# A change to a kernel

A Trainium2 kernel in raw Bass. Each change is traced through the code before it is run; then its result is given, and at the end why.

## The inputs

From the reference program:

~~~python
kernel_name = 'mk_gnn_resnorm_d1_gnn_r8_f559d2'
_drawn_inputs = setup_inputs
def setup_inputs(seed: int=0):
    np.random.seed(seed)
    _w = jnp.asarray
    def _rec_inputs():
        import jax
        import jax.numpy as jnp
        _gk = jax.random.key(seed)
        x = -0.0009044 + 1 * jax.random.normal(jax.random.fold_in(_gk, 1), (12500, 32), jnp.float32)
        src = jax.random.randint(jax.random.fold_in(_gk, 2), (200000,), 0, 12500, jnp.int32)
        dst = jnp.minimum((12500 * jax.random.uniform(jax.random.fold_in(_gk, 3), (200000,)) ** 2.0).astype(jnp.int32), 99999)
        _o = jnp.argsort(dst, stable=True)
        src = src[_o]
        dst = dst[_o]
        edge_type_86 = jax.random.randint(jax.random.fold_in(_gk, 12), (200000,), 0, 86, jnp.int32)
        return (x, src, dst, edge_type_86)
    x, src, dst, edge_type_86 = _rec_inputs()
    def _L0_gnn_setup():
        import jax, jax.numpy as jnp
        import numpy as np
        N_NODES = 6250
        N_EDGES = 100000
        INP_DIM = 32
        OUT_DIM = 32
        ATTN_DIM = 32
        NUM_RELS = 86
        NUM_BASES = 16
        GAMMA = 0.0
        key = jax.random.key(seed)
        ks = jax.random.split(key, 12)
        return {'h': jax.random.normal(ks[0], (N_NODES, INP_DIM), jnp.float32), 'weight': jax.random.normal(ks[1], (NUM_BASES, INP_DIM, OUT_DIM), jnp.float32), 'w_comp': jax.random.normal(ks[2], (NUM_RELS, NUM_BASES), jnp.float32), 'self_loop_weight': jax.random.normal(ks[3], (INP_DIM, OUT_DIM), jnp.float32), 'A1_w': jax.random.normal(ks[4], (ATTN_DIM, INP_DIM), jnp.float32), 'A1_b': jax.random.normal(ks[5], (ATTN_DIM,), jnp.float32), 'A2_w': jax.random.normal(ks[6], (ATTN_DIM, INP_DIM), jnp.float32), 'A2_b': jax.random.normal(ks[7], (ATTN_DIM,), jnp.float32), 'rel_emb': jax.random.normal(ks[8], (NUM_RELS, ATTN_DIM), jnp.float32), 'src': jax.random.randint(ks[9], (N_EDGES,), 0, N_NODES, jnp.int32), 'dst': jax.random.randint(ks[10], (N_EDGES,), 0, N_NODES, jnp.int32), 'etype': jax.random.randint(ks[11], (N_EDGES,), 0, NUM_RELS, jnp.int32)}
    _L0_gnn_all = _L0_gnn_setup()
    _L0_gnn_in = {k: v for k, v in _L0_gnn_all.items() if k in ('weight', 'w_comp', 'self_loop_weight', 'A1_w', 'A1_b', 'A2_w', 'A2_b', 'rel_emb')}
    del _L0_gnn_all
    return {'x': x, 'src': src, 'dst': dst, 'edge_type_86': edge_type_86, 'L0_gnn_weight': _L0_gnn_in['weight'], 'L0_gnn_w_comp': _L0_gnn_in['w_comp'], 'L0_gnn_self_loop_weight': _L0_gnn_in['self_loop_weight'], 'L0_gnn_A1_w': _L0_gnn_in['A1_w'], 'L0_gnn_A1_b': _L0_gnn_in['A1_b'], 'L0_gnn_A2_w': _L0_gnn_in['A2_w'], 'L0_gnn_A2_b': _L0_gnn_in['A2_b'], 'L0_gnn_rel_emb': _L0_gnn_in['rel_emb']}
def setup_inputs(seed=0):
    import zlib
    import numpy as np
    out = dict(_drawn_inputs(seed))
    spreads = {}
    factors = {}
    for name, (base, spread) in spreads.items():
        noise = np.random.default_rng([zlib.crc32(name.encode()), seed]).standard_normal(out[name].shape)
        drawn = base * np.exp(spread * noise) if base else spread * noise
        out[name] = jnp.asarray(drawn.astype(out[name].dtype))
    for name, factor in factors.items():
        out[name] = (out[name] * factor).astype(out[name].dtype)
    return out
~~~

## The kernel

This version passes the check below. Parts that the changes do not touch are left out, as marked.

~~~python
from contextlib import ExitStack
import concourse.bass as bass
from concourse import mybir
F32 = mybir.dt.float32
BF16 = mybir.dt.bfloat16
I32 = mybir.dt.int32
ALU = mybir.AluOpType
ACT = mybir.ActivationFunctionType
AX_X = mybir.AxisListType.X
def build(nc, x, src, dst, etype, weight, w_comp, w_self, a1_w, a1_b, a2_w, a2_b, rel_emb, out):
    P = 128
    N, D = x.shape
    E = src.shape[0]
    R, NB = w_comp.shape
    D1 = D + 1
    CK = NB + D1
    UW = (NB + 1) * D
    HALF = UW // 2
    KB = NB * D // P
    ROWS = N + P
    SCALE = float(D) ** -0.5
    EPS = 1e-5
    HP = 32
# ... lines 24 to 31 stand in the diff
    PT = NT // NPIECE
    FC = 6
    HC = FC // 2
# ... lines 35 to 41 stand in the diff
    ENDG = NG - TURNS * SLOTS
    EP = NG // GPP
    EW = GPP * GE
    EFULL = E // EW
    EREST = E - EFULL * EW
    EQ = 64
    NHALF = -(-E // HE)
    FAR = -1
    NOREL = R
    GC = 125
    GN = E // GC
# ... lines 53 to 59 stand in the diff
    z_dram = nc.dram_tensor("z_rows", (ROWS, UW), F32).ap()
    meta_dram = nc.dram_tensor("edge_meta", (NG, 2, P, HC * 2), I32).ap()
    row_dram = nc.dram_tensor("edge_window_row", (NG, GE), BF16).ap()
    typ_dram = nc.dram_tensor("edge_relation", (NG, GE), BF16).ap()
    with ExitStack() as ctx:
        def sb(name, shape, dt):
            return ctx.enter_context(nc.sbuf_tensor(name, shape, dt))
        def psum(name, shape, dt):
            return ctx.enter_context(nc.psum_tensor(name, shape, dt))
        def sem(name):
            return ctx.enter_context(nc.semaphore(name))
        ident = sb("ident", [P, P], F32)
# ... lines 72 to 74 left out
        iota_p = sb("iota_p", [P, 1], F32)
# ... lines 76 to 78 left out
        ones = sb("ones", [P, 1], F32)
        zero = sb("zero", [P, 2 * UW], F32)
        xr = sb("xr", [NPART, NT * D], F32)
        a1 = sb("a1", [D, D1], F32)
# ... lines 83 to 92 stand in the diff
        qf = sb("qf", [NPART, NT * D1], F32)
        qr = sb("qr", [NPART, NT * D1], F32)
        q3_flat = sb("q3", [NPART, NT * 3 * D1], BF16)
# ... lines 96 to 105 stand in the diff
        f_s = sb("f_s", [P, 2, FC, WIN], F32)
        f_u = sb("f_u", [P, 2 * FC * UW], F32)
        f_prod = sb("f_prod", [P, FC, D1], F32)
        f_sc = sb("f_sc", [P, 2, FC], F32)
        f_th = sb("f_th", [P, 2, FC], F32)
        f_w = sb("f_w", [P, 2, FC, NB + 1], F32)
        f_zs = sb("f_zs", [P, UW], F32)
        f_zts = sb("f_zts", [P, KB + 1, P], F32)
        acc = sb("acc", [P, ROWS], F32)
        accT = acc[HP:HP + D, :]
# ... lines 116 to 131 stand in the diff
        g_x = sb("g_x", [GC, D1], F32)
        g_q = sb("g_q", [GC, 3 * D1], BF16)
        g_rel = sb("g_rel", [GC, 3 * CK], BF16)
        g_v = sb("g_v", [GC, D1], F32)
        g_c = sb("g_c", [GC, CK], F32)
        g_sc = sb("g_sc", [GC, 4], F32)
        g_w = sb("g_w", [GC, NB + 1], F32)
# ... lines 139 to 144 left out
        g_zrow = f_u[0:GC, 3 * UW:4 * UW]
        y = qf[:, 0:NT * D].rearrange("p (t d) -> p t d", d=D)
        y2 = qr[:, 0:NT * D].rearrange("p (t d) -> p t d", d=D)
        mean = sb("mean", [NPART, NT], F32)
        var = sb("var", [NPART, NT], F32)
        ps = [psum(f"ps{i}", [P, 512], F32) for i in range(8)]
        z_ps = [ps[0:2], ps[2:4]]
        s_ps = [[bank[:, HALF:HALF + HC * WIN // 2].bitcast(BF16).rearrange("p (c n) -> p c n", c=HC) for bank in z] for z in z_ps]
# ... lines 153 to 162 stand in the diff
        w_loaded = sem("w_loaded")
        x_loaded = sem("x_loaded")
        pool_const = sem("pool_const")
        const = sem("const")
        small_mm = sem("small_mm")
        small_copied = sem("small_copied")
        xT_turned = sem("xT_turned")
        xT_copied = sem("xT_copied")
        q_made = sem("q_made")
        q_copied = sem("q_copied")
        split = sem("split")
        q_part = sem("q_part")
        q_rest = sem("q_rest")
        tables = sem("tables")
        acc_clear = sem("acc_clear")
        meta_loaded = [sem(f"meta_loaded{k}") for k in range(SLOTS)]
        rows_loaded = [sem(f"rows_loaded{k}") for k in range(SLOTS)]
        gathered = [sem(f"gathered{k}") for k in range(SLOTS)]
        sp_turn = sem("sp_turn")
        pool_turn = sem("pool_turn")
        onehots = sem("onehots")
# ... lines 184 to 191 left out
        u_ready = sem("u_ready")
# ... lines 193 to 216 left out
        std_ready = sem("std_ready")
        var_ready = sem("var_ready")
        out_ready = sem("out_ready")
        centred = sem("centred")
# ... lines 221 to 246 stand in the diff
            general = sp.value_load(flag[0:1, 0:1], min_val=0, max_val=2 * E)
            sp.wait_ge(e_stored, 48)
            def load_meta(g, k):
                sp.dma_start(f_meta[:, k].rearrange("p (h c) m -> p h (c m)", h=2), meta_dram[bass.ds(g, 1)].rearrange("a h p m -> (a p) h m")).then_inc(meta_loaded[k], 16)
            def load_rows(g, k):
                sp.dma_start(f_row[:, k, :], row_dram[bass.ds(g, 1), :].broadcast_to([P, GE])).then_inc(rows_loaded[k], 16)
                sp.dma_start(f_typ[:, k, :], typ_dram[bass.ds(g, 1), :].broadcast_to([R, GE])).then_inc(rows_loaded[k], 16)
            def load_q(g, k):
                for half in range(2):
# ... lines 256 to 262 stand in the diff
                sp.wait_ge(g_cleared, NZ * 16)
                with sp.Fori(0, GN) as i:
                    sp.dma_start(g_idx[:, 0:1], col(src[bass.ds(i * GC, GC)])).then_inc(g_loaded[0], 16)
                    sp.dma_start(g_idx[:, 1:2], col(dst[bass.ds(i * GC, GC)])).then_inc(g_loaded[1], 16)
                    sp.dma_start(g_idx[:, 2:3], col(etype[bass.ds(i * GC, GC)])).then_inc(g_loaded[2], 16)
                    sp.dma_start(g_row[:], dst[bass.ds(i * GC, GC)].rearrange("(a b) -> a b", a=1).broadcast_to([GC, GC])).then_inc(g_loaded[3], 16)
                    sp.wait_ge(g_scattered, i * 16 + 16).then_inc(sp_turn, 1)
                sp.dma_start(g_zrow, z_dram[0:GC, :]).then_inc(r_loaded, 16)
                with sp.Fori(1, NT) as t:
                    sp.wait_ge(r_turned, t).then_inc(sp_turn, 1)
                    sp.dma_start(g_zrow, z_dram[bass.ds(t * GC, GC), :]).then_inc(r_loaded, 16)
# ... lines 274 to 294 stand in the diff
                sp.dma_start(out_rows[:, n * PT:(n + 1) * PT, :], y2[:, n * PT:(n + 1) * PT, :]).then_inc(out_stored, 16)
# ... lines 296 to 317 stand in the diff
                        pool.wait_ge(g_loaded[k], i * 16 + 16).then_inc(pool_turn, 1)
                    gather(g_x[:, 0:D], x, g_idx[:, 0:1]).then_inc(g_gathered[0], 16)
                    gather(g_q[:], q_dram, g_idx[:, 1:2]).then_inc(g_gathered[1], 16)
                    gather(g_rel[:], rel_dram, g_idx[:, 2:3]).then_inc(g_gathered[2], 16)
                    gather(g_z, z_dram, g_idx[:, 1:2]).then_inc(g_gathered[3], 16)
                    pool.wait_ge(g_vec, i * GV + GV).then_inc(pool_turn, 1)
                    nc.gpsimd.indirect_dma_start(z_dram, bass.IndirectOffsetOnAxis(ap=g_sidx[:], axis=0), g_new, None).then_inc(g_scattered, 16)
            with pool.Else():
                def turn(i, groups):
                    for k in range(groups):
                        slot, use = k % SLOTS, i + k // SLOTS
# ... lines 329 to 335 stand in the diff
        def _(act):
# ... lines 337 to 367 stand in the diff
                act.wait_ge(score_ready, g + 1)
                nc.scalar.activation(f_th[:, k % 2, :], f_sc[:, k % 2, :], ACT.Tanh, scale=SCALE).then_inc(tanh_ready, 1)
            def last_flags(g, k, use, first):
                if not first:
                    act.wait_ge(u_ready, (g - 1) * 2)
                act.wait_ge(meta_loaded[k % SLOTS], use * 16 + 16)
                nc.scalar.copy(f_w[:, k % 2, :, NB], f_meta[:, k % SLOTS].bitcast(F32)[:, :, 1]).then_inc(last_ready, 1)
            def copy_s(g, k):
                act.wait_ge(s_turned, g + 1)
                for h in range(2):
                    last = nc.scalar.copy(f_s[:, k % 2, h * HC:(h + 1) * HC, :], s_ps[k % 2][h])
                last.then_inc(s_ready, 1)
            def copy_z(g, k, first):
# ... lines 381 to 383 left out
                for h in range(2):
                    nc.scalar.copy(f_zs[:, h * HALF:(h + 1) * HALF], z_ps[k % 2][h][:, 0:HALF]).then_inc(z_copied, 1)
# ... lines 386 to 404 left out
            with act.Else():
# ... lines 406 to 421 left out
                copy_z(NG - 1, ENDG - 1, False)
                copy_zt(NG - 1, False)
            for n in range(NPIECE):
                t = slice(n * PT, (n + 1) * PT)
                act.wait_ge(centred, n + 1)
                nc.scalar.activation(y2[:, t, :], y[:, t, :], ACT.Square).then_inc(squared, 1)
                if n:
                    root(n - 1)
# ... lines 430 to 465 stand in the diff
                first = (c // HC) * HE + c % HC
# ... lines 467 to 479 stand in the diff
                    w = (c // HC) * WIN
                    last = nc.tensor.transpose(s_ps[k % 2][c // HC][:, c % HC, :], chunk(f_dT, k, c)[w:w + WIN, :], ident16[w:w + WIN, w:w + WIN])
                last.then_inc(s_turned, 1)
            def scatter(g, k, pair):
                if pair == 0:
                    pe.wait_ge(s_ready, g + 1)
                    pe.wait_ge(u_ready, g * 2 + 1)
                if pair == 1:
                    pe.wait_ge(u_ready, g * 2 + 2)
                for h in range(2):
                    for c in (pair, pair + HC):
                        w = (c // HC) * WIN
                        last = nc.tensor.matmul(z_ps[k % 2][h][w:w + WIN, 0:HALF], f_s[:, k % 2, c, :], fu2[:, k % 2, c, h * HALF:(h + 1) * HALF],
                                                start=(pair == 0), stop=(pair == HC - 1))
                if pair == HC - 1:
                    last.then_inc(scattered, 1)
# ... lines 496 to 509 left out
            with pe.If(general > 0):
                with pe.Fori(0, GN) as i:
                    pe.wait_ge(g_vec, i * GV + 15)
                    for h in range(2):
                        last = nc.tensor.matmul(ps[h][0:GC, 0:HALF], g_same, g_u[:, h * HALF:(h + 1) * HALF], start=True, stop=True)
                    last.then_inc(g_summed, 1)
                with pe.Fori(0, NT) as t:
# ... lines 517 to 519 left out
                    nc.tensor.transpose(ps[1][0:D, 0:GC], g_zrow[:, KB * P:UW], ident[0:GC, 0:GC]).then_inc(r_turned, 1)
# ... lines 521 to 523 left out
                    nc.tensor.matmul(ps[2][HP:HP + D, 0:GC], ws[:], f_zts[0:D, KB, 0:GC], start=False, stop=True).then_inc(r_summed, 1)
                    pe.wait_ge(r_stored, t + 1)
                pe.nop()
            with pe.Else():
                def turn(i, groups, peel, end):
                    for k in range(groups):
                        g = i * SLOTS + k
                        scatter(g, k, 0)
                        if not (peel and k == 0):
                            turn_z(g - 1, peel and k == 1)
# ... lines 534 to 540 stand in the diff
                        scatter(g, k, 2)
                add_vq(0, 0, 0)
                turn_s(0, 0)
                add_vq(1, 1, 0)
                turn(0, SLOTS, True, False)
                with pe.Fori(1, TURNS) as i:
                    turn(i, SLOTS, False, False)
                turn(TURNS, ENDG, False, True)
                turn_z(NG - 1, False)
                weigh(NG - 1, False)
            pe.wait_ge(h_done, 1)
            for b in range(NH):
                if b >= 6:
                    pe.wait_ge(y_ready, b - 5)
                for j in range(HB):
                    t = b * HB + j
                    last = nc.tensor.transpose(ps[b % 6][0:NPART, j * D:(j + 1) * D], accT[:, t:N:NT], ident[HP:HP + D, HP:HP + D])
# ... lines 558 to 617 stand in the diff
            dve.wait_ge(const, 9)
            dve.wait_ge(bases_loaded, 16)
# ... lines 620 to 630 stand in the diff
                nc.vector.tensor_tensor(f_prod[:], vq_ps[k % 2][:, :, NB:CK], f_x[:, k % SLOTS], ALU.mult).then_inc(prod_ready, 1)
                dve.wait_ge(prod_ready, g + 1)
                nc.vector.tensor_reduce(f_sc[:, k % 2, :], f_prod[:], AX_X, ALU.add).then_inc(score_ready, 1)
            def spread(g, k, first):
                dve.wait_ge(tanh_ready, g + 1)
                nc.vector.scalar_tensor_tensor(out=f_w[:, k % 2, :, 0:NB], in0=f_th[:, k % 2, :].rearrange("p (c o) -> p c o", o=1).broadcast_to([P, FC, NB]),
                                               scalar=0.0, in1=vq_ps[k % 2][:, :, 0:NB], op0=ALU.max, op1=ALU.mult).then_inc(w_ready, 1)
# ... lines 638 to 641 left out
                for chunks in ((0, HC), (1, 2, HC + 1, HC + 2)):
                    for c in chunks:
                        last = nc.vector.tensor_tensor(fu[:, k % 2, c], f_w[:, k % 2, c, :].rearrange("p (b o) -> p b o", o=1).broadcast_to([P, NB + 1, D]),
                                                       f_x[:, k % SLOTS, c, 0:D].rearrange("p (o d) -> p o d", o=1).broadcast_to([P, NB + 1, D]), ALU.mult)
                    last.then_inc(u_ready, 1)
# ... lines 647 to 656 left out
            with dve.If(general > 0):
                with dve.Fori(0, GN) as i:
# ... lines 659 to 681 left out
                    nc.vector.scalar_tensor_tensor(out=g_w[:, 0:NB], in0=g_sc[:, 1:2].broadcast_to([GC, NB]), scalar=0.0, in1=g_c[:, 0:NB],
                                                   op0=ALU.max, op1=ALU.mult).then_inc(g_vec, 1)
                    dve.wait_ge(g_vec, i * GV + 13)
                    nc.vector.tensor_scalar(g_sc[:, 2:3], g_sc[:, 2:3], spare_row[0:GC, 0:1], g_w[:, NB:NB + 1], ALU.subtract, ALU.mult).then_inc(g_vec, 1)
                    nc.vector.tensor_tensor(g_u.rearrange("p (b d) -> p b d", d=D),
                                            g_w[:].rearrange("p (b o) -> p b o", o=1).broadcast_to([GC, NB + 1, D]),
                                            g_x[:, 0:D].rearrange("p (o d) -> p o d", o=1).broadcast_to([GC, NB + 1, D]), ALU.mult).then_inc(g_vec, 1)
                    dve.wait_ge(g_vec, i * GV + 15)
                    nc.vector.tensor_scalar(g_sidx[:], g_sc[:, 2:3], spare_row[0:GC, 0:1], None, ALU.add).then_inc(g_vec, 1)
# ... lines 691 to 693 left out
                    nc.vector.tensor_copy(g_new[:, NB * D:UW], ps[1][0:GC, NB * D - HALF:HALF]).then_inc(g_vec, 1)
                with dve.Fori(0, NT) as t:
                    dve.wait_ge(r_summed, t + 1)
                    nc.vector.tensor_copy(accT[:, bass.ds(t * GC, GC)], ps[2][HP:HP + D, 0:GC]).then_inc(r_stored, 1)
                dve.wait_ge(r_stored, NT)
                nc.vector.tensor_copy(accT[:, 0:1], accT[:, 0:1]).then_inc(h_done, 1)
            with dve.Else():
                def turn(i, groups, peel, end):
                    for k in range(groups):
                        g = i * SLOTS + k
                        if not (peel and k < 2):
# ... lines 705 to 711 stand in the diff
                one_hots(0, 0, 0, True)
                one_hots(1, 1, 0, True)
                turn(0, SLOTS, True, False)
                with dve.Fori(1, TURNS) as i:
                    turn(i, SLOTS, False, False)
                turn(TURNS, ENDG, False, True)
                add_h(NG - 2, window_bases(NG - 2), False)
                add_h(NG - 1, window_bases(NG - 1), False)
                dve.wait_ge(h_added, 2 * NG)
# ... lines 721 to 723 left out
            def centre(n):
                t = slice(n * PT, (n + 1) * PT)
                for b in range(n * PT // HB, (n + 1) * PT // HB):
                    dve.wait_ge(h_turned, b + 1)
                    nc.vector.scalar_tensor_tensor(out=qf[:, b * HB * D:(b + 1) * HB * D], in0=ps[b % 6][0:NPART, 0:HB * D],
                                                   scalar=0.0, in1=xr[:, b * HB * D:(b + 1) * HB * D], op0=ALU.max, op1=ALU.add).then_inc(y_ready, 1)
                dve.wait_ge(y_ready, (n + 1) * PT // HB)
                nc.vector.tensor_reduce(mean[:, t], y[:, t, :], AX_X, ALU.add).then_inc(norm, 1)
# ... lines 732 to 771 left out
~~~

## The check

Each version is built for the chip and then run in the instruction-level simulator with its race detector on. The run must end, and the outputs must be finite and agree with the reference within bounds. A version can fail by a data race, a semaphore race, a deadlock, NaN or inf, wrong values, a read of memory that it has not written, or a refusal by the build. The simulator fills memory that was never written with NaN and refuses most reads of bytes that still belong to an earlier tile.

## Change 1, to the kernel above

~~~diff
--- before.py
+++ after.py
@@ -24,8 +24,13 @@
     NPART = 125
     NT = N // NPART
     QB = 4
-    NQ = NT // QB
-    EDGES_AT = 5
+    QW = QB * D1
+    NBLK = NT // QB
+    BB = 3
+    NQ = -(-NBLK // BB)
+    PARTS_OF = 3
+    QBUF = 4
+    QBANK = 3
     HB = 5
     NH = NT // HB
     NPIECE = 4
@@ -35,7 +40,8 @@
     HE = HC * P
     GE = FC * P
     WIN = P // 2
-    SLOTS = 4
+    SLOTS = 8
+    RS = 4
     GPP = 3
     NG = -(-E // (GE * GPP)) * GPP
     TURNS = NG // SLOTS - 1
@@ -53,7 +59,7 @@
     GV = 17
     ZB = 2 * GC
     NZ = N // ZB + 1
-    assert N == NPART * NT == GC * NT and E == GC * GN and N % ZB == 0 and NT % QB == 0 and NT % HB == 0
+    assert SLOTS == 2 * RS and N == NPART * NT == GC * NT and E == GC * GN and N % ZB == 0 and NT % QB == 0 and NT % HB == 0
     assert EP <= P and EFULL == EP - 1 and EQ <= EFULL and NT % 2 == 0
     q_dram = nc.dram_tensor("q_table", (ROWS, 3 * D1), BF16).ap()
     rel_dram = nc.dram_tensor("relation_table", (R, 3 * CK), BF16).ap()
@@ -83,10 +89,12 @@
         a2 = sb("a2", [D, D1], F32)
         rel = sb("rel", [R, D], F32)
         relT = sb("relT", [D, R], F32)
-        bmat = sb("bmat", [D1, D1], F32)
         wf = sb("wf", [P, KB, D], F32)
         ws = sb("ws", [D, D], F32)
-        xT = sb("xT", [D1, 2, QB * NPART], F32)
+        bblock = sb("bblock", [P, QW], F32)
+        a2_bias = sb("a2_bias", [D, NPART], F32)
+        q_bias = sb("q_bias", [NPART, D1], F32)
+        xT = sb("xT", [P, QBUF, BB * NPART], F32)
         relf = sb("relf", [R, CK], F32)
         relr = sb("relr", [R, CK], F32)
         rel3 = sb("rel3", [R, 3, CK], BF16)
@@ -96,10 +104,11 @@
         q3 = q3_flat[:].rearrange("p (t a c) -> p t a c", a=3, c=D1)
         flag = sb("flag", [1, 1], I32)
         bases = sb("bases", [1, 2 * NG], I32)
+        f_src = sb("f_src", [P, SLOTS, FC], I32)
         f_meta = sb("f_meta", [P, SLOTS, FC, 2], I32)
-        f_row = sb("f_row", [P, SLOTS, GE], BF16)
-        f_typ = sb("f_typ", [R, SLOTS, GE], BF16)
-        f_q = sb("f_q", [P, SLOTS, 3, D1], BF16)
+        f_row = sb("f_row", [P, RS, GE], BF16)
+        f_typ = sb("f_typ", [R, RS, GE], BF16)
+        f_q = sb("f_q", [P, RS, 3, D1], BF16)
         f_x = sb("f_x", [P, SLOTS, FC, D1], F32)
         f_dT = sb("f_dT", [P, 2, GE], BF16)
         f_rT = sb("f_rT", [R, 2, GE], BF16)
@@ -116,16 +125,18 @@
         qf3, qr3 = (t[:].rearrange("p (t c) -> p t c", c=D1) for t in (qf, qr))
         fu = f_u[:].rearrange("p (s c b d) -> p s c b d", s=2, c=FC, b=NB + 1)
         fu2 = f_u[:].rearrange("p (s c w) -> p s c w", s=2, c=FC)
-        e_dst, e_next = (f_u[0:EP, k * EW:(k + 1) * EW].bitcast(I32) for k in range(2))
-        e_src = qr[0:EP, 0:EW].bitcast(I32)
-        e_typ = q3_flat[0:EP, 0:2 * EW].bitcast(I32)
+        e_dst = f_u[0:EP, 0:EW + 1].bitcast(I32)
+        e_src = f_u[0:EP, EW + 1:2 * EW + 1].bitcast(I32)
         e_meta = acc[0:EP, 0:2 * EW].bitcast(I32).rearrange("p (e c) -> p e c", c=2)
         e_metaf = acc[0:EP, 0:2 * EW].rearrange("p (e c) -> p e c", c=2)
-        e_row = acc[0:EP, 2 * EW:3 * EW]
+        e_typ = acc[0:EP, 2 * EW:3 * EW].bitcast(I32)
         e_row16 = acc[0:EP, 3 * EW:3 * EW + EW // 2].bitcast(BF16)
         e_typ16 = acc[0:EP, 3 * EW + EW // 2:4 * EW].bitcast(BF16)
-        e_bad = acc[0:EP, 4 * EW:5 * EW]
-        e_badn = sb("e_badn", [EP, 1], F32)
+        e_down = acc[0:EP, 4 * EW:5 * EW]
+        e_shift = sb("e_shift", [EP, 2 * GPP], F32)
+        e_count = sb("e_count", [EP, 2 * GPP + 1], F32)
+        e_total = sb("e_total", [1, 1], F32)
+        e_halves = e_dst[:, 0:EW].rearrange("p (a e) -> p a e", e=HE)
         g_idx = sb("g_idx", [GC, 3], I32)
         g_sidx = sb("g_sidx", [GC, 1], I32)
         g_row = sb("g_row", [GC, GC], I32)
@@ -153,10 +164,15 @@
         vq_ps = [ps[4][:, 0:FC * CK].rearrange("p (c k) -> p c k", c=FC), ps[5][:, 0:FC * CK].rearrange("p (c k) -> p c k", c=FC)]
         zt_ps, zl_ps, h_ps = ps[6], ps[7][0:D, 0:P], ps[7][HP:HP + D, 0:P]
         e_set = sem("e_set")
-        e_loaded = sem("e_loaded")
-        e_made = sem("e_made")
+        first_loaded = sem("first_loaded")
+        dst_loaded = sem("dst_loaded")
+        src_loaded = sem("src_loaded")
+        typ_loaded = sem("typ_loaded")
+        e_shifted = sem("e_shifted")
+        e_row_made = sem("e_row_made")
         e_cast = sem("e_cast")
-        e_count = sem("e_count")
+        last_made = sem("last_made")
+        e_checked = sem("e_checked")
         e_stored = sem("e_stored")
         bases_loaded = sem("bases_loaded")
         flag_set = sem("flag_set")
@@ -221,26 +237,41 @@
         squared = sem("squared")
         out_stored = sem("out_stored")
         block = ctx.enter_context(nc.Block())
+        NPARTS = -(-NQ // PARTS_OF)
+        TABLES = NPARTS + 2
         def col(ap):
             return ap.rearrange("(a b) -> a b", b=1)
+        def row_use(i, k):
+            return i * (SLOTS // RS) + k // RS
+        def blocks(b):
+            return range(b * BB, min(NBLK, (b + 1) * BB))
+        def piece(n):
+            return slice(n * PARTS_OF * BB * QB, min(NT, (n + 1) * PARTS_OF * BB * QB))
         @block.sync
         def _(sp):
-            def edges(tile, array, skip):
-                sp.dma_start(tile[0:EFULL, :], array[skip:skip + EFULL * EW].rearrange("(p c) -> p c", c=EW)).then_inc(e_loaded, 16)
-                sp.dma_start(tile[EFULL:EP, 0:EREST - skip], array[skip + EFULL * EW:E].rearrange("(p c) -> p c", p=1)).then_inc(e_loaded, 16)
+            def edges(tile, array, loaded):
+                sp.dma_start(tile[0:EFULL, 0:EW], array[0:EFULL * EW].rearrange("(p c) -> p c", c=EW)).then_inc(loaded, 16)
+                sp.dma_start(tile[EFULL:EP, 0:EREST], array[EFULL * EW:E].rearrange("(p c) -> p c", p=1)).then_inc(loaded, 16)
+            for g in range(0, SLOTS, 2):
+                sp.dma_start(f_src[:, g:g + 2, :].rearrange("p g (h c) -> p (g h) c", c=HC),
+                             src[g * GE:(g + 2) * GE].rearrange("(g p c) -> p g c", c=HC, p=P)).then_inc(first_loaded, 16)
             sp.wait_ge(e_set, 4)
-            edges(e_dst, dst, 0)
-            edges(e_next, dst, 1)
-            sp.dma_start(xr[:], x.rearrange("(p t) d -> p (t d)", t=NT)).then_inc(x_loaded, 16)
-            edges(e_src, src, 0)
-            edges(e_typ, etype, 0)
-            sp.wait_ge(e_set, 5)
+            edges(e_dst, dst, dst_loaded)
+            sp.dma_start(e_dst[0:EFULL, EW:EW + 1], col(dst[EW:EFULL * EW + 1:EW]),
+                         allow_slow_non_contiguous=True).then_inc(dst_loaded, 16)
+            for n in range(2):
+                half = slice(n * (NT // 2 + 2) * D, NT * D if n else (NT // 2 + 2) * D)
+                sp.dma_start(xr[:, half], x.rearrange("(p t) d -> p (t d)", t=NT)[:, half]).then_inc(x_loaded, 16)
+            edges(e_src, src, src_loaded)
+            edges(e_typ, etype, typ_loaded)
             sp.dma_start(bases[:, 0:NHALF], dst[0:E:HE].rearrange("(p c) -> p c", p=1),
                          allow_slow_non_contiguous=True).then_inc(bases_loaded, 16)
-            sp.wait_ge(e_made, 5)
-            sp.wait_ge(e_cast, 3)
+            sp.wait_ge(e_row_made, 2 * GPP)
+            sp.dma_start(row_dram.rearrange("(p a) e -> p (a e)", a=GPP), e_row16).then_inc(e_stored, 16)
+            sp.wait_ge(last_made, 1)
+            sp.wait_ge(e_cast, 1)
             sp.dma_start(meta_dram.rearrange("(p a) h q c -> p (a h q c)", a=GPP), e_meta.rearrange("p e c -> p (e c)")).then_inc(e_stored, 16)
-            sp.dma_start(row_dram.rearrange("(p a) e -> p (a e)", a=GPP), e_row16).then_inc(e_stored, 16)
+            sp.wait_ge(e_cast, 2)
             sp.dma_start(typ_dram.rearrange("(p a) e -> p (a e)", a=GPP), e_typ16).then_inc(e_stored, 16)
             sp.wait_ge(bases_loaded, 16)
             sp.wait_ge(flag_set, 1)
@@ -256,7 +287,7 @@
                     base = sp.value_load(bases[0:1, bass.ds(2 * g + half, 1)], min_val=0, max_val=N - 1)
                     sp.dma_start(f_q[half * WIN:(half + 1) * WIN, k].rearrange("p a c -> p (a c)"), q_dram[bass.ds(base, WIN), :]).then_inc(rows_loaded[k], 16)
             with sp.If(general > 0):
-                sp.wait_ge(tables, 48)
+                sp.wait_ge(tables, TABLES * 16)
                 sp.dma_start(z_dram[0:P, :], zero[:, 0:UW]).then_inc(g_cleared, 16)
                 for k in range(NZ - 1):
                     sp.dma_start(z_dram[P + k * ZB:P + (k + 1) * ZB, :].rearrange("(p r) c -> p (r c)", r=2), zero[0:GC, :]).then_inc(g_cleared, 16)
@@ -274,21 +305,25 @@
             with sp.Else():
                 for k in range(SLOTS):
                     load_meta(k, k)
-                for k in range(SLOTS):
+                for k in range(RS):
                     load_rows(k, k)
-                sp.wait_ge(tables, 48)
-                for k in range(SLOTS):
+                sp.wait_ge(tables, TABLES * 16)
+                for k in range(RS):
                     load_q(k, k)
                 def turn(i, groups):
                     for k in range(groups):
                         g = i * SLOTS + k
                         sp.wait_ge(u_ready, i * (SLOTS * 2) + (k + 1 - SLOTS) * 2).then_inc(sp_turn, 1)
                         load_meta(g, k % SLOTS)
-                        load_rows(g, k % SLOTS)
-                        load_q(g, k % SLOTS)
+                        load_rows(g - RS, k % RS)
+                        load_q(g - RS, k % RS)
                 with sp.Fori(1, TURNS) as i:
                     turn(i, SLOTS)
                 turn(TURNS, ENDG)
+                for g in range(NG - RS, NG):
+                    sp.wait_ge(u_ready, (g - RS + 1) * 2)
+                    load_rows(g, g % RS)
+                    load_q(g, g % RS)
             out_rows = out.rearrange("(p t) d -> p t d", t=NT)
             for n in range(NPIECE):
                 sp.wait_ge(out_ready, n + 1)
@@ -296,22 +331,24 @@
             sp.wait_ge(out_stored, 16 * NPIECE)
         @block.gpsimd
         def _(pool):
-            for tile, value, first in ((e_dst, FAR, EREST), (e_next, FAR, EREST - 1), (e_src, 0, EREST), (e_typ, NOREL, EREST)):
-                nc.gpsimd.memset(tile[EQ:EP, first:EW], value).then_inc(e_set, 1)
-            nc.gpsimd.memset(bases[:], 0).then_inc(e_set, 1)
-            pool.wait_ge(e_set, 5)
-            nc.gpsimd.memset(zero[:], 0.0).then_inc(pool_const, 1)
             nc.gpsimd.memset(ident[:], 0.0).then_inc(pool_const, 1)
             nc.gpsimd.iota(iota_pi[:], pattern=[[0, 1]], base=0, channel_multiplier=1).then_inc(pool_const, 1)
             nc.gpsimd.iota(iota_ri[:], pattern=[[1, P]], base=0, channel_multiplier=0).then_inc(pool_const, 1)
-            pool.wait_ge(pool_const, 2)
+            pool.wait_ge(pool_const, 1)
             nc.gpsimd.affine_select(out=ident[:], in_=ident[:], compare_op=ALU.not_equal, fill=1.0, base=0,
                                     pattern=[[-1, P]], channel_multiplier=1).then_inc(pool_const, 1)
+            def gather(into, table, index):
+                return nc.gpsimd.indirect_dma_start(into, None, table, bass.IndirectOffsetOnAxis(ap=index, axis=0))
+            for g in range(SLOTS):
+                if g % 2 == 0:
+                    pool.wait_ge(first_loaded, SLOTS * 8)
+                for c in range(FC):
+                    gather(f_x[:, g, c, 0:D], x, f_src[:, g, c:c + 1]).then_inc(gathered[g], 16)
             pool.wait_ge(flag_set, 1)
             general = pool.value_load(flag[0:1, 0:1], min_val=0, max_val=2 * E)
-            def gather(into, table, index):
-                return nc.gpsimd.indirect_dma_start(into, None, table, bass.IndirectOffsetOnAxis(ap=index, axis=0))
             with pool.If(general > 0):
+                for g in range(SLOTS):
+                    pool.wait_ge(gathered[g], 16 * FC)
                 pool.wait_ge(g_cleared, NZ * 16)
                 with pool.Fori(0, GN) as i:
                     for k in range(4):
@@ -329,7 +366,7 @@
                         pool.wait_ge(meta_loaded[slot], use * 16 + 16).then_inc(pool_turn, 1)
                         for c in range(FC):
                             gather(f_x[:, slot, c, 0:D], x, f_meta[:, slot, c, 0:1]).then_inc(gathered[slot], 16)
-                with pool.Fori(0, TURNS) as i:
+                with pool.Fori(1, TURNS) as i:
                     turn(i, SLOTS)
                 turn(TURNS, ENDG)
         @block.scalar
@@ -337,31 +374,38 @@
             for tile, array in ((a1[:, 0:D], a1_w), (a1[:, D:D1], col(a1_b)), (a2[:, 0:D], a2_w), (a2[:, D:D1], col(a2_b)), (rel[:], rel_emb),
                                 (relf[:, 0:NB], w_comp), (wf[:], weight.rearrange("(k b) i o -> (b i) k o", k=KB)), (ws[:], w_self)):
                 act.dma_start(tile, array).then_inc(w_loaded, 16)
+            act.wait_ge(dst_loaded, 48)
+            for h in range(2 * GPP):
+                act.wait_ge(e_shifted, h % 2 + 1)
+                nc.scalar.activation(e_row16[:, h * HE:(h + 1) * HE], e_halves[:, h, :], ACT.Identity, bias=e_shift[:, h:h + 1]).then_inc(e_row_made, 1)
             for b in range(NQ):
                 act.wait_ge(xT_turned, b + 1)
-                if b >= 2:
-                    act.wait_ge(q_made, b - 1)
-                nc.scalar.copy(xT[0:D, b % 2, :], ps[b % 2][0:D, 0:QB * NPART]).then_inc(xT_copied, 1)
-                if b == EDGES_AT:
-                    act.wait_ge(e_loaded, 128)
+                if b >= QBUF:
+                    act.wait_ge(q_made, b + 1 - QBUF)
+                width = len(blocks(b)) * NPART
+                nc.scalar.copy(xT[:, b % QBUF, 0:width], ps[b % QBUF][:, 0:width]).then_inc(xT_copied, 1)
+                if b == PARTS_OF - 1:
+                    act.wait_ge(src_loaded, 32)
                     nc.scalar.copy(e_meta[:, :, 0], e_src).then_inc(e_cast, 1)
+                if b == 2 * PARTS_OF - 1:
+                    act.wait_ge(typ_loaded, 32)
                     nc.scalar.copy(e_typ16, e_typ).then_inc(e_cast, 1)
-                    act.wait_ge(e_made, 5)
-                    nc.scalar.copy(e_row16, e_row).then_inc(e_cast, 1)
-            for part in range(3):
-                for h in range(2):
-                    if part == 0 and h == 0:
-                        act.wait_ge(q_copied, NQ)
-                    if part:
-                        act.wait_ge(q_rest, part * 2 + h - 1)
-                    t = slice(h * NT // 2, (h + 1) * NT // 2)
-                    nc.scalar.copy(q3[:, t, part, :], (qf3, qr3, qf3)[part][:, t, :]).then_inc(q_part, 1)
-            act.wait_ge(pool_const, 1)
+            act.wait_ge(e_set, 5)
             act.dma_start(q_dram[N:ROWS, :], zero[:].bitcast(BF16)[:, 0:3 * D1]).then_inc(tables, 16)
             act.wait_ge(split, 5)
             act.dma_start(rel_dram, rel3[:].rearrange("r a c -> r (a c)")).then_inc(tables, 16)
-            act.wait_ge(q_part, 6)
-            act.dma_start(q_dram[0:N, :].rearrange("(p t) c -> p (t c)", t=NT), q3_flat[:]).then_inc(tables, 16)
+            for part in range(3):
+                for n in range(NPARTS):
+                    if part == 0:
+                        act.wait_ge(q_copied, min(NQ, (n + 1) * PARTS_OF))
+                    else:
+                        act.wait_ge(q_rest, (part - 1) * NPARTS + n + 1)
+                    t = piece(n)
+                    nc.scalar.copy(q3[:, t, part, :], (qf3, qr3, qf3)[part][:, t, :]).then_inc(q_part, 1)
+                    if part == 2:
+                        act.wait_ge(q_part, 2 * NPARTS + n + 1)
+                        act.dma_start(q_dram[0:N, :].rearrange("(p t) c -> p t c", t=NT)[:, t, :],
+                                      q3[:, t, :, :].rearrange("p t a c -> p t (a c)")).then_inc(tables, 16)
             act.wait_ge(flag_set, 1)
             general = act.value_load(flag[0:1, 0:1], min_val=0, max_val=2 * E)
             def tanh(g, k):
@@ -430,36 +474,39 @@
             root(NPIECE - 1)
         @block.tensor
         def _(pe):
-            pe.wait_ge(pool_const, 5)
+            pe.wait_ge(pool_const, 4)
             pe.wait_ge(w_loaded, 128)
             nc.tensor.transpose(ps[4][0:D, 0:R], rel[:], ident[0:R, 0:R]).then_inc(small_mm, 1)
-            nc.tensor.matmul(ps[5][0:D1, 0:D1], a2[:], a1[:], start=True, stop=True).then_inc(small_mm, 1)
-            pe.wait_ge(small_copied, 1)
+            for j in range(QB):
+                nc.tensor.matmul(ps[5][j * D:(j + 1) * D, j * D1:(j + 1) * D1], a2[:, 0:D], a1[:], start=True, stop=True).then_inc(small_mm, 1)
+            pe.wait_ge(small_copied, 2)
             nc.tensor.matmul(ps[6][0:R, 0:D1], relT[:], a1[:], start=True, stop=True).then_inc(small_mm, 1)
-            pe.wait_ge(x_loaded, 16)
-            pe.wait_ge(small_copied, 3)
+            nc.tensor.matmul(ps[7][0:NPART, 0:D1], a2_bias[:], a1[:], start=True, stop=True).then_inc(small_mm, 1)
+            pe.wait_ge(small_copied, 4 + QB)
+            def turn_x(b):
+                pe.wait_ge(x_loaded, 16 if blocks(b)[-1] < NBLK // 2 + 1 else 32)
+                if b >= QBUF:
+                    pe.wait_ge(xT_copied, b + 1 - QBUF)
+                for j in blocks(b):
+                    last = nc.tensor.transpose(ps[b % QBUF][:, (j - b * BB) * NPART:(j - b * BB + 1) * NPART],
+                                               xr[:, j * QB * D:(j + 1) * QB * D], ident[0:NPART, 0:NPART])
+                last.then_inc(xT_turned, 1)
             def make_q(b):
                 pe.wait_ge(xT_copied, b + 1)
-                if b >= 2:
-                    pe.wait_ge(q_copied, b - 1)
-                for j in range(QB):
-                    last = nc.tensor.matmul(ps[2 + b % 2][0:NPART, j * D1:(j + 1) * D1], xT[:, b % 2, j * NPART:(j + 1) * NPART],
-                                            bmat[:], start=True, stop=True)
+                if b >= QBANK:
+                    pe.wait_ge(q_copied, b + 1 - QBANK)
+                for j in range(len(blocks(b))):
+                    last = nc.tensor.matmul(ps[QBUF + b % QBANK][0:NPART, j * QW:(j + 1) * QW], xT[:, b % QBUF, j * NPART:(j + 1) * NPART],
+                                            bblock[:], start=True, stop=True)
                 last.then_inc(q_made, 1)
+            turn_x(0)
+            turn_x(1)
             for b in range(NQ):
-                if b >= 2:
-                    pe.wait_ge(xT_copied, b - 1)
-                for j in range(QB):
-                    t = b * QB + j
-                    last = nc.tensor.transpose(ps[b % 2][0:D, j * NPART:(j + 1) * NPART], xr[:, t * D:(t + 1) * D], ident[0:NPART, 0:NPART])
-                last.then_inc(xT_turned, 1)
-                if b >= 1:
-                    make_q(b - 1)
-                if b == EDGES_AT:
-                    pe.wait_ge(e_count, 1)
-                    pe.wait_ge(const, 3)
-                    nc.tensor.matmul(ps[7][0:1, 0:1], e_badn[:], ones[0:EP, :], start=True, stop=True).then_inc(small_mm, 1)
-            make_q(NQ - 1)
+                if b + 2 < NQ:
+                    turn_x(b + 2)
+                make_q(b)
+            pe.wait_ge(e_checked, 5)
+            nc.tensor.matmul(ps[7][0:1, 0:2 * GPP + 1], ones[0:EP, :], e_count[:], start=True, stop=True).then_inc(small_mm, 1)
             pe.wait_ge(flag_set, 1)
             general = pe.value_load(flag[0:1, 0:1], min_val=0, max_val=2 * E)
             def chunk(tile, k, c):
@@ -467,13 +514,13 @@
                 return tile[:, k % 2, first:(c // HC + 1) * HE:HC]
             def add_vq(g, k, use):
                 pe.wait_ge(onehots, g + 1)
-                pe.wait_ge(rows_loaded[k % SLOTS], use * 64 + 64)
+                pe.wait_ge(rows_loaded[k % RS], use * 64 + 64)
                 for c in range(FC):
                     out_c = vq_ps[k % 2][:, c, :]
                     for a in range(3):
                         nc.tensor.matmul(out_c, chunk(f_rT, k, c), rel3[:, a, :], start=(a == 0), stop=False)
                     for a in range(3):
-                        last = nc.tensor.matmul(out_c[:, NB:CK], chunk(f_dT, k, c), f_q[:, k % SLOTS, a, :], start=False, stop=(a == 2))
+                        last = nc.tensor.matmul(out_c[:, NB:CK], chunk(f_dT, k, c), f_q[:, k % RS, a, :], start=False, stop=(a == 2))
                 last.then_inc(vq_ready, 1)
             def turn_s(g, k):
                 for c in range(FC):
@@ -534,7 +581,7 @@
                         if not (end and k == groups - 1):
                             turn_s(g + 1, k + 1)
                         if not (end and k >= groups - 2):
-                            add_vq(g + 2, k + 2, i + (k + 2) // SLOTS)
+                            add_vq(g + 2, k + 2, row_use(i, k + 2))
                         scatter(g, k, 1)
                         if not (peel and k == 0):
                             weigh(g - 1, peel and k == 1)
@@ -558,60 +605,79 @@
                 last.then_inc(h_turned, 1)
         @block.vector
         def _(dve):
-            nc.vector.memset(xT[D:D1, :, :], 1.0).then_inc(const, 1)
+            for tile, value, first in ((e_dst, FAR, EREST), (e_src, 0, EREST), (e_typ, NOREL, EREST)):
+                nc.vector.memset(tile[EQ:EP, first:], value).then_inc(e_set, 1)
+            nc.vector.memset(bases[:], 0).then_inc(e_set, 1)
+            nc.vector.memset(bblock[:], 0.0).then_inc(const, 1)
             nc.vector.memset(g_x[:, D:D1], 1.0).then_inc(const, 1)
             nc.vector.memset(ones[:], 1.0).then_inc(const, 1)
             nc.vector.memset(f_x[:, :, :, D], 1.0).then_inc(const, 1)
+            nc.vector.memset(zero[:], 0.0).then_inc(e_set, 1)
+            dve.wait_ge(w_loaded, 128)
+            nc.vector.tensor_copy(a2_bias[:], a2[:, D:D1].broadcast_to([D, NPART])).then_inc(small_copied, 1)
+            dve.wait_ge(small_mm, 1)
+            nc.vector.tensor_copy(relT[:], ps[4][0:D, 0:R]).then_inc(small_copied, 1)
+            dve.wait_ge(const, 1)
+            for j in range(QB):
+                dve.wait_ge(small_mm, j + 2)
+                nc.vector.tensor_copy(bblock[j * D:(j + 1) * D, j * D1:(j + 1) * D1], ps[5][j * D:(j + 1) * D, j * D1:(j + 1) * D1]).then_inc(small_copied, 1)
+            dve.wait_ge(small_mm, QB + 2)
+            nc.vector.tensor_copy(relf[:, NB:CK], ps[6][0:R, 0:D1]).then_inc(small_copied, 1)
+            dve.wait_ge(small_mm, QB + 3)
+            nc.vector.tensor_copy(q_bias[:], ps[7][0:NPART, 0:D1]).then_inc(small_copied, 1)
+            dve.wait_ge(dst_loaded, 48)
+            firsts = e_halves[:, :, 0].rearrange("p (a h) -> p a h", h=2)
+            shifts = e_shift[:].rearrange("p (a h) -> p a h", h=2)
+            for h in range(2):
+                nc.vector.tensor_scalar(shifts[:, :, h], firsts[:, :, h], -1.0, float(h * WIN), ALU.mult, ALU.add).then_inc(e_shifted, 1)
+            nc.vector.tensor_tensor(e_metaf[:, :, 1], e_dst[:, 0:EW], e_dst[:, 1:EW + 1], ALU.not_equal).then_inc(last_made, 1)
+            nc.vector.tensor_tensor(e_down, e_dst[:, 0:EW], e_dst[:, 1:EW + 1], ALU.is_gt).then_inc(e_checked, 1)
+            def copy_q(b):
+                dve.wait_ge(q_made, b + 1)
+                tiles = len(blocks(b)) * QB
+                nc.vector.tensor_tensor(qf3[:, b * BB * QB:b * BB * QB + tiles, :],
+                                        ps[QBUF + b % QBANK][0:NPART, 0:tiles * D1].rearrange("p (t c) -> p t c", c=D1),
+                                        q_bias[:].rearrange("p (o c) -> p o c", o=1).broadcast_to([NPART, tiles, D1]), ALU.add).then_inc(q_copied, 1)
+            for b in range(0, PARTS_OF):
+                copy_q(b)
+            dve.wait_ge(e_checked, 1)
+            nc.vector.tensor_reduce(e_count[:, 2 * GPP:2 * GPP + 1], e_down, AX_X, ALU.add).then_inc(e_checked, 1)
+            for b in range(PARTS_OF, 2 * PARTS_OF):
+                copy_q(b)
+            nc.vector.tensor_reduce(e_count[:, 0:2 * GPP], e_halves, AX_X, ALU.max).then_inc(e_checked, 1)
+            dve.wait_ge(e_checked, 3)
+            nc.vector.tensor_tensor(e_count[:, 0:2 * GPP], e_count[:, 0:2 * GPP], e_halves[:, :, 0], ALU.subtract).then_inc(e_checked, 1)
+            dve.wait_ge(e_checked, 4)
+            nc.vector.tensor_scalar(e_count[:, 0:2 * GPP], e_count[:, 0:2 * GPP], float(WIN), None, ALU.is_ge).then_inc(e_checked, 1)
+            for b in range(2 * PARTS_OF, NQ):
+                copy_q(b)
+            dve.wait_ge(small_copied, QB + 3)
+            nc.vector.tensor_copy(rel3[:, 0, :], relf[:]).then_inc(split, 1)
+            dve.wait_ge(split, 1)
+            nc.vector.tensor_tensor(relr[:], relf[:], rel3[:, 0, :], ALU.subtract).then_inc(split, 1)
+            dve.wait_ge(split, 2)
+            nc.vector.tensor_copy(rel3[:, 1, :], relr[:]).then_inc(split, 1)
+            dve.wait_ge(split, 3)
+            nc.vector.tensor_tensor(relf[:], relr[:], rel3[:, 1, :], ALU.subtract).then_inc(split, 1)
+            dve.wait_ge(split, 4)
+            nc.vector.tensor_copy(rel3[:, 2, :], relf[:]).then_inc(split, 1)
+            for part in range(2):
+                for n in range(NPARTS):
+                    dve.wait_ge(q_part, part * NPARTS + n + 1)
+                    full, rest = ((qf3, qr3), (qr3, qf3))[part]
+                    nc.vector.tensor_tensor(rest[:, piece(n), :], full[:, piece(n), :], q3[:, piece(n), part, :], ALU.subtract).then_inc(q_rest, 1)
+                if part == 0:
+                    dve.wait_ge(small_mm, QB + 4)
+                    nc.vector.tensor_reduce(e_total[:], ps[7][0:1, 0:2 * GPP + 1], AX_X, ALU.add).then_inc(e_checked, 1)
+                    dve.wait_ge(e_checked, 6)
+                    nc.vector.tensor_scalar(flag[:], e_total[:], -1.0, None, ALU.add).then_inc(flag_set, 1)
             dve.wait_ge(pool_const, 4)
             nc.vector.tensor_copy(iota_p[:], iota_pi[:]).then_inc(const, 1)
             nc.vector.tensor_copy(iota_r[:], iota_ri[:]).then_inc(const, 1)
-            dve.wait_ge(pool_const, 5)
             nc.vector.tensor_copy(ident16[:], ident[:]).then_inc(const, 1)
             dve.wait_ge(const, 7)
             nc.vector.tensor_scalar(upper[:], iota_r[:], iota_p[:, 0:1], None, ALU.is_gt).then_inc(const, 1)
             nc.vector.tensor_scalar(spare_row[:], iota_p[:], float(N), None, ALU.add).then_inc(const, 1)
-            dve.wait_ge(e_loaded, 128)
-            halves = e_dst.rearrange("p (a e) -> p a e", e=HE)
-            nc.vector.tensor_tensor(e_row.rearrange("p (a e) -> p a e", e=HE), halves,
-                                    halves[:, :, 0:1].broadcast_to([EP, 2 * GPP, HE]), ALU.subtract).then_inc(e_made, 1)
-            nc.vector.tensor_tensor(e_metaf[:, :, 1], e_dst, e_next, ALU.not_equal).then_inc(e_made, 1)
-            nc.vector.tensor_tensor(e_bad, e_dst, e_next, ALU.is_gt).then_inc(e_made, 1)
-            dve.wait_ge(e_made, 3)
-            nc.vector.scalar_tensor_tensor(out=e_bad, in0=e_row, scalar=float(WIN), in1=e_bad,
-                                           op0=ALU.is_ge, op1=ALU.add).then_inc(e_made, 1)
-            dve.wait_ge(e_made, 4)
-            right = e_row.rearrange("p (a h e) -> p a h e", h=2, e=HE)[:, :, 1, :]
-            nc.vector.tensor_scalar(right, right, float(WIN), None, ALU.add).then_inc(e_made, 1)
-            nc.vector.tensor_reduce(e_badn[:], e_bad, AX_X, ALU.add).then_inc(e_count, 1)
-            dve.wait_ge(small_mm, 1)
-            nc.vector.tensor_copy(relT[:], ps[4][0:D, 0:R]).then_inc(small_copied, 1)
-            dve.wait_ge(small_mm, 2)
-            nc.vector.tensor_copy(bmat[:], ps[5][0:D1, 0:D1]).then_inc(small_copied, 1)
-            dve.wait_ge(small_mm, 3)
-            nc.vector.tensor_copy(relf[:, NB:CK], ps[6][0:R, 0:D1]).then_inc(small_copied, 1)
-            for b in range(NQ):
-                dve.wait_ge(q_made, b + 1)
-                nc.vector.tensor_copy(qf[:, b * QB * D1:(b + 1) * QB * D1], ps[2 + b % 2][0:NPART, 0:QB * D1]).then_inc(q_copied, 1)
-                if b == EDGES_AT:
-                    dve.wait_ge(small_mm, 4)
-                    nc.vector.tensor_scalar(flag[:], ps[7][0:1, 0:1], -1.0, None, ALU.add).then_inc(flag_set, 1)
-                if b == EDGES_AT + 1:
-                    dve.wait_ge(small_copied, 3)
-                    nc.vector.tensor_copy(rel3[:, 0, :], relf[:]).then_inc(split, 1)
-                    dve.wait_ge(split, 1)
-                    nc.vector.tensor_tensor(relr[:], relf[:], rel3[:, 0, :], ALU.subtract).then_inc(split, 1)
-                    dve.wait_ge(split, 2)
-                    nc.vector.tensor_copy(rel3[:, 1, :], relr[:]).then_inc(split, 1)
-                    dve.wait_ge(split, 3)
-                    nc.vector.tensor_tensor(relf[:], relr[:], rel3[:, 1, :], ALU.subtract).then_inc(split, 1)
-                    dve.wait_ge(split, 4)
-                    nc.vector.tensor_copy(rel3[:, 2, :], relf[:]).then_inc(split, 1)
-            for part in range(2):
-                for h in range(2):
-                    dve.wait_ge(q_part, part * 2 + h + 1)
-                    t = slice(h * NT // 2, (h + 1) * NT // 2)
-                    full, rest = ((qf3, qr3), (qr3, qf3))[part]
-                    nc.vector.tensor_tensor(rest[:, t, :], full[:, t, :], q3[:, t, part, :], ALU.subtract).then_inc(q_rest, 1)
             dve.wait_ge(e_stored, 48)
             nc.vector.memset(accT, 0.0).then_inc(acc_clear, 1)
             dve.wait_ge(acc_clear, 1)
@@ -620,11 +686,11 @@
             dve.wait_ge(flag_set, 1)
             general = dve.value_load(flag[0:1, 0:1], min_val=0, max_val=2 * E)
             def one_hots(g, k, use, first):
-                dve.wait_ge(rows_loaded[k % SLOTS], use * 64 + 64)
+                dve.wait_ge(rows_loaded[k % RS], use * 64 + 64)
                 if not first:
                     dve.wait_ge(s_turned, g - 1)
-                nc.vector.tensor_scalar(f_dT[:, k % 2, :], f_row[:, k % SLOTS, :], iota_p[:, 0:1], None, ALU.is_equal)
-                nc.vector.tensor_scalar(f_rT[:, k % 2, :], f_typ[:, k % SLOTS, :], iota_p[0:R, 0:1], None, ALU.is_equal).then_inc(onehots, 1)
+                nc.vector.tensor_scalar(f_dT[:, k % 2, :], f_row[:, k % RS, :], iota_p[:, 0:1], None, ALU.is_equal)
+                nc.vector.tensor_scalar(f_rT[:, k % 2, :], f_typ[:, k % RS, :], iota_p[0:R, 0:1], None, ALU.is_equal).then_inc(onehots, 1)
             def score(g, k, use):
                 dve.wait_ge(vq_ready, g + 1)
                 dve.wait_ge(gathered[k % SLOTS], use * 16 * FC + 16 * FC)
@@ -705,7 +771,7 @@
                             base = window_bases(g - 2)
                         score(g, k, i + k // SLOTS)
                         if not (end and k >= groups - 2):
-                            one_hots(g + 2, k + 2, i + (k + 2) // SLOTS, False)
+                            one_hots(g + 2, k + 2, row_use(i, k + 2), False)
                         if not (peel and k < 2):
                             add_h(g - 2, base, peel and k == 2)
                         spread(g, k, peel and k < 2)
~~~

### Trace

1. The diff in order:
- Constants: `QW`=132, `NBLK`=25, `BB`=3, `NQ`=9, `PARTS_OF`=3, `QBUF`=4, `QBANK`=3, `SLOTS`=8, `RS`=4. So `TURNS`=31 and `ENDG`=13.
- Tiles: `bmat` goes. `bblock`, `a2_bias`, `q_bias` and `f_src` arrive, `xT` is regrown, and `f_row`, `f_typ`, `f_q` take `RS` slots.
- Edge views are re-aliased onto `f_u` and `acc`, with new `e_shift`, `e_count`, `e_total`.
- Semaphores: `e_loaded` splits into `dst_loaded`, `src_loaded`, `typ_loaded`; others are new.
- SP: first `src` loads, a boundary column, `x` in two DMAs, a lag of `RS` for rows.
- Pool: early gathers for eight groups; its turns start at 1.
- ACT: `e_row16`, `xT` copies, table pieces.
- PE: block-diagonal product on ps[4..6], transposes on ps[0..3].
- DVE: memsets, bias, new check, `row_use`.

2. Sizes. E=200000, `GE`=768, `EW`=2304, `NG`=261, `EP`=87, `EFULL`=86, `EREST`=1856. `e_dst` is `f_u` columns 0:2305 and `e_src` 2305:4609, width 2304, inside 6528. The `acc` views end at 11520, under 12628. `e_src` matches `e_meta[:, :, 0]` in shape.

3. Is the boundary column right? `dst[EW:EFULL * EW + 1:EW]` gives indices 2304..198144, 86 values for partitions 0..85. Partition 86 column 2304 keeps FAR from `memset(tile[EQ:EP, first:], value)`. The DMAs wait for `e_set` 4, which counts all four memsets in DVE order, and readers wait for 48, the total of three DMAs. Closed.

4. Does the new flag give 0 on sorted input? The end edge against FAR counts one in `e_down`. Each half adds one if max minus first reaches 64; wholly padded halves give 0. At the sparse end a half of 384 edges spans about 48 nodes, so the total is 1 and the flag 0. `e_checked` runs 1, 2, 3, 4, 5 before the PE sum into ps[7] and 6 at `e_total`. `small_mm` runs 1, 2..5, 6, 7, 8, which matches `j + 2`, `QB + 2`, `QB + 3`, `QB + 4`. `small_copied` reaches 8 = `4 + QB`.

5. Does DVE reading ps[5] quadrant j collide with PE writing quadrant j+1? Outputs start at partitions 0, 32, 64, 96. The Trainium skill's PSUM page states that different quadrants of one bank may be accessed together and that `first_mm` clears only the written quadrants. No collision there.

6. Is the q arithmetic intact? Each 32-row block of `bblock` holds `a2[:, 0:D]`ᵀ·`a1`, and one transpose of [125,128] puts four tiles on 128 partitions. The bias `a2_b`·`a1` is added by `copy_q`. For b=0, blocks 0..2 fill tiles 0..11, 396 columns of a bank; b=4 writes ps[0] after `xT_copied` 1; b=8 has block 24 only, 125 columns into the transpose bank and 132 out. `bblock` is cleared before its diagonal is written, by `const` 1. The results stand.

7. Are the row values right? `e_shift` is minus the first plus 0 or 64, columns 0,2,4 at `e_shifted` 1 and 1,3,5 at 2. ACT waits `h % 2 + 1` for each half. SP waits 6 before storing. Values 0..127 are exact in bf16.

8. Do ring slots line up? First trip i=1, k=0: wait `u_ready` 2, load meta 8 into slot 0 and rows 4 into slot 0, both last read by group 0 or older. Middle, i=2, k=5: g=21, wait 28, meta slot 5, rows 17 in slot 1. Tail: groups 257..260 wait for `(g - 3) * 2`, slots 1, 2, 3, 0. `row_use` gives 2i + k//4 = g//4, matching 64 increments per use. DVE needs rows g+2 in turn g, and they need only `u(g-2)`: no cycle.

9. Early gathers: `f_src` [128, 4, 3] per DMA takes edges half·384 + 3p + c, the same order as `edge_meta`. Pool waits `first_loaded` 64, the full total of four DMAs. Each slot gets six gathers, 96, as `score` expects at use 0. Pool turn 1 waits for 32 on `meta_loaded[0]`, which follows `u(0)`. This closes.

10. Table pieces: pieces are 0:36, 36:72, 72:100. `q_copied` waits are 3, 6, 9; `q_rest` waits 1..6 and `q_part` 1..9 follow. `TABLES`=5 gives 80, and readers wait for the total. `zero` is set by `e_set` 5 before ACT stores it. Old aliases are done before the main loop, through `e_stored` 48 and DVE's waits on `e_checked`.

11. Does the first `turn_x` really wait for the first half of `xr`? SP issues two DMAs back to back in `for n in range(2)`, columns 0:1664 and 1664:3200, each with `.then_inc(x_loaded, 16)` on the one semaphore. Nothing on SP waits between them. PE does `pe.wait_ge(x_loaded, 16 if blocks(b)[-1] < NBLK // 2 + 1 else 32)`. For b=0, 1, 2, 3 the last block is 2, 5, 8, 11, so the wait is 16; from b=4, last block 14, it is 32.

12. Can the second DMA's increments meet that 16? The Trainium skill's DMA page says a DMA's 16 is made of separate engine completions, that completion is not FIFO per issuing engine, and that two DMAs in flight on one semaphore can fill each other's count. For 125 partitions it gives k=5, with the remaining 11 written at once. Two such DMAs can put 22 on `x_loaded` before data lands. So `x_loaded` ≥ 16 does not name the first half.

13. Does another wait on PE's path cover this? Before `turn_x(0)` PE waits for `pool_const` 4, `w_loaded` 128 and `small_copied` 2 and 8. None of these chains from an `x_loaded` completion; `small_copied` depends on weights and DVE. `dst_loaded` is not waited for there, and would not cover `x` anyway. The removed code issued one `xr` DMA, for which 16 was the full count. Transposes of `xr[:, 0:128]` therefore can run before those bytes are known to be there.

14. Weighing: slots, counts, shapes and banks close. The remaining fault is the partial wait on a semaphore shared by two unordered DMAs. Its form is a wait that different increments can meet. The resulting early read of `xr` would be the data-race face of it, but the semaphore ambiguity comes first. The residual doubt is whether the detector treats two DMAs of one queue as ordered. The forecast is a semaphore race on `x_loaded`.

Verdict before the run: it fails with a semaphore race (chance of passing: 25 in 100).

### Result

The version failed with a semaphore race.

~~~text
SemaphoreRace: PE (I-2602) waits for semaphore $114 x_loaded >= 16, which can be met by SP (I-60) (incremented it to 16) and also by SP (I-61) (incremented it to 32): on hardware the wait may pass after either.
~~~

## Trying a fix

Steps 11 and 12 found it: PE I-2602, `x_loaded` >= 16, is open to both `xr` DMAs, SP I-60 (to 16) and I-61 (to 32). Each half needs its own count. `dst_loaded`, `first_loaded` and `tables`, which several DMAs raise as well, are waited for at their totals.

~~~diff
--- before.py
+++ after.py
@@ -179,4 +179,5 @@
         w_loaded = sem("w_loaded")
         x_loaded = sem("x_loaded")
+        x_rest = sem("x_rest")
         pool_const = sem("pool_const")
         const = sem("const")
@@ -262,5 +263,5 @@
             for n in range(2):
                 half = slice(n * (NT // 2 + 2) * D, NT * D if n else (NT // 2 + 2) * D)
-                sp.dma_start(xr[:, half], x.rearrange("(p t) d -> p (t d)", t=NT)[:, half]).then_inc(x_loaded, 16)
+                sp.dma_start(xr[:, half], x.rearrange("(p t) d -> p (t d)", t=NT)[:, half]).then_inc(x_rest if n else x_loaded, 16)
             edges(e_src, src, src_loaded)
             edges(e_typ, etype, typ_loaded)
@@ -485,5 +486,5 @@
             pe.wait_ge(small_copied, 4 + QB)
             def turn_x(b):
-                pe.wait_ge(x_loaded, 16 if blocks(b)[-1] < NBLK // 2 + 1 else 32)
+                pe.wait_ge(x_loaded if blocks(b)[-1] < NBLK // 2 + 1 else x_rest, 16)
                 if b >= QBUF:
                     pe.wait_ge(xT_copied, b + 1 - QBUF)
~~~

Each semaphore now gets one DMA, so 16 is its full count. Blocks 0..12 read columns below 1664; from b=4 PE waits for `x_rest`, having already waited for `x_loaded`, so both halves are covered. One semaphore is added. Left-out lines may use `x_loaded`, where 32 would now deadlock, though the old total was 16. The main risk is a second fault in the early gathers or the row ring; their printed counts close. Chance of passing: 77 in 100.

The patched version passed the check.

The run confirms that one semaphore per half of `xr` closes the fault and that no second one shows in the simulator; the patched version was not run on a chip. The patch cures the fault and keeps the two loads in flight together. The forecast's risk about left-out lines was a guess, and no deadlock came of it. Waiting for 32 in every `turn_x` would also serve, but would give up the early start on the first half.

## Why change 1 failed

The rule that decides the case is on the Trainium skill's DMA page: completion is not FIFO per issuing engine, and two DMAs in flight on one semaphore can fill each other's count. Before the change one DMA loaded all of `xr`, so 16 was its full count. By the same page a chip could be harmed too: the transposes could read `xr` before its bytes arrive. That harm was not run.

The trace in hindsight. The forecast was right, by the true cause. Steps 11 and 12 decided it, with the wait of 16 for b=0 to 3 and the 11 + 11 = 22 early increments; step 13 found that no other wait on PE before `turn_x(0)` covers the load. The result settles step 14's doubt: the checker does not treat two DMAs of one queue as ordered for this wait. The pass of the patched version agrees with the closures of the ring slots, counts and flag, but it does not print the flag or show which branch ran.

To carry over. When one DMA load is split into several on the same semaphore, check every wait below the full total: unless the DMAs that the wait does not count are ordered after that wait, or after the completion of the DMAs that it counts, a partial count does not say which of them has landed.
